# A change to a kernel

A Trainium2 kernel in Tile. Each change is traced through the code before it is run; then its result is given, and at the end why.

## The kernel

This version passes the check below. Parts that the changes do not touch are left out, as marked.

~~~python
import math
from contextlib import ExitStack
import concourse.bass as bass
import concourse.tile as tile
from concourse import mybir
from concourse.masks import make_identity, make_upper_triangular
from concourse._compat import with_exitstack
F32 = mybir.dt.float32
I32 = mybir.dt.int32
AF = mybir.ActivationFunctionType
OP = mybir.AluOpType
AX = mybir.AxisListType
PSUM = bass.MemoryType.PSUM
DRAM = bass.MemoryType.DRAM
DVE = mybir.EngineType.DVE
PE = mybir.EngineType.PE
P = 128
N = 3125
D = 256
KD = D // P
NT = 25
NP = NT * P
E = 50000
EP, EC = 125, 400
NB = 416
TB = 4
A_RBF, A_W, A_AT, A_FROM, AW = 0, 64, 65, 66, 67
B_EA, B_ONE, B_T, B_AT, B_FROM, BW = 0, 16, 17, 18, 19, 20
NEXP = 8
LOG2 = math.log(2.0)
BIG = 1.0e30
GROUP_BOUND = "a node tile's index is a sum of at most 24 comparisons"
BLOCKS = [(t, min(4, NT - t)) for t in range(0, NT, 4)]
CAP = math.ceil(1.25 * N / NEXP)
FLT_MAX = 3.4028234663852886e38
class Ctx:
    pass
def bcast(ap, n):
    return ap.rearrange("p (m o) -> p m o", o=1).to_broadcast([ap.shape[0], ap.shape[1], n])
def repeat(ap, n):
    return ap.rearrange("p (o m) -> p o m", o=1).to_broadcast([ap.shape[0], n, ap.shape[1]])
def load_rows(c, pool, src, name):
    n = src.shape[0]
    t = pool.tile([1, n], F32, name=name)
    c.nc.sync.dma_start(t, src.rearrange("(o n) -> o n", o=1))
    return t
def load_bcast(c, pool, src, name):
    n = src.shape[0]
    t = pool.tile([P, n], F32, name=name)
    c.nc.sync.dma_start(t, src.rearrange("(o n) -> o n", o=1).to_broadcast([P, n]))
    return t
def load_w(c, pool, src, name, **kw):
    k, n = src.shape
    p = min(k, P)
    t = pool.tile([p, k // p, n], F32, name=name, **kw)
    c.nc.sync.dma_start(t, src.rearrange("(c p) n -> p c n", p=p))
    return t
def load_cols(c, pool, ps, src, name):
    nc = c.nc
    flat = src if len(src.shape) == 1 else src.rearrange("e n -> (e n)")
    m = flat.shape[0] // P
    rows = pool.tile([m, P], F32, name=name + "_r")
    nc.sync.dma_start(rows, flat.rearrange("(m p) -> m p", p=P))
    pt = ps.tile([P, m], F32, name="pcols")
    nc.tensor.transpose(pt, rows, c.ident[:m, :m])
    t = pool.tile([P, m], F32, name=name)
    nc.vector.tensor_copy(t, pt)
    return t
def layernorm(c, residual):
    nc, tc = c.nc, c.tc
    with tc.tile_pool(name="ln", bufs=3) as wp, tc.tile_pool(name="ln1", bufs=1) as w1, tc.tile_pool(
        name="lnps", bufs=3, space=PSUM
    ) as pp:
        mv = w1.tile([P, NT, 2], F32, name="mv")
        for t in range(NT):
            st = wp.tile([P, 6], F32, name="st")
            nc.vector.bn_stats(st, c.x[:, t, :])
            nc.vector.bn_aggr(mv[:, t, :], st)
        rstd = w1.tile([P, NT], F32, name="rstd")
        root = nc.scalar.activation(rstd, mv[:, :, 1], AF.Sqrt, bias=c.eps[:, 0:1])
        nc.vector.reciprocal(rstd, rstd)
        for t in range(NT):
            y = wp.tile([P, D], F32, name="y")
            nc.vector.tensor_scalar(
                y, c.x[:, t, :], mv[:, t, 0:1], rstd[:, t : t + 1], op0=OP.subtract, op1=OP.mult
            )
            pt = pp.tile([P, KD, P], F32, name="pt")
            for k in range(KD):
                nc.tensor.transpose(pt[:, k, :], y[:, k * P : (k + 1) * P], c.ident)
            nc.scalar.copy(c.yT[:, :, t * P : (t + 1) * P], pt)
            if residual:
                nc.vector.tensor_add(c.x[:, t, :], c.x[:, t, :], y)
    return root
def dense(c, ps, t, w, brow=None):
    nc = c.nc
    for k in range(KD):
        nc.tensor.matmul(
            ps, c.yT[:, k, t * P : (t + 1) * P], w[:, k, :], start=(k == 0),
            stop=(k == KD - 1 and brow is None),
        )
    if brow is not None:
        nc.tensor.matmul(ps, c.ones[0:1, :], brow, start=False, stop=True)
def ssp(c, wp, out, ps, b, n):
    nc = c.nc
    a = wp.tile([P, 512], F32, name="ssp_a")
    nc.scalar.activation(a[:, :n], ps, AF.Abs, bias=b)
    nc.scalar.activation(a[:, :n], a[:, :n], AF.Exp, scale=-1.0)
    nc.scalar.activation(a[:, :n], a[:, :n], AF.Ln, bias=1.0)
    r = wp.tile([P, 512], F32, name="ssp_r")
    nc.vector.tensor_scalar(r[:, :n], ps, b, 0.0, op0=OP.add, op1=OP.max)
    nc.vector.scalar_tensor_tensor(out, r[:, :n], -LOG2, a[:, :n], op0=OP.add, op1=OP.add)
def groups_of(c, grp, b, n, engine):
    _, regs = c.nc.values_load_multi_w_load_instructions(
        grp[0:1, b : b + n], engines=[engine], min_val=0, max_val=NT - 1,
        skip_runtime_bounds_check_because=GROUP_BOUND,
    )
    return regs
def at(ap, reg):
    return ap[:, bass.ds(reg, 1), :].rearrange("p a d -> p (a d)")
def gather(c, out, table, idx):
    c.nc.gpsimd.indirect_dma_start(
        out=out, out_offset=None, in_=table, in_offset=bass.IndirectOffsetOnAxis(ap=idx, axis=0)
    )
def one_hot(c, out, to):
    c.nc.vector.tensor_scalar(out, c.iota, to, None, op0=OP.is_equal)
def edge_places(c, keep, cp, wp, pp, key, other, rec, width, grp):
    nc = c.nc
    ki = cp.tile([EP, EC], I32, name="ki")
    oi = cp.tile([EP, EC], I32, name="oi")
    nc.sync.dma_start(ki, key.rearrange("(p c) -> p c", p=EP))
    nc.sync.dma_start(oi, other.rearrange("(p c) -> p c", p=EP))
    pad = cp.tile([P, width], F32, name="pad")
# ... lines 133 to 135 left out
    rows = rec.rearrange("(t p) w -> p t w", p=P)
    for t0 in range(0, NB, NB // 4):
        nc.scalar.dma_start(rows[:, t0 : t0 + NB // 4, :], repeat(pad, NB // 4))
    ti = cp.tile([EP, EC], I32, name="ti")
    gf = cp.tile([EP, EC], F32, name="gf")
    lf = cp.tile([EP, EC], F32, name="lf")
    of = cp.tile([EP, EC], F32, name="of")
    nc.vector.tensor_single_scalar(ti, ki, 7, op=OP.logical_shift_right)
# ... lines 144 to 147 left out
    cnt = cp.tile([EP, NT], F32, name="cnt")
    for g in range(NT):
        m = wp.tile([EP, EC], F32, name="m")
        nc.vector.tensor_scalar(m, gf, float(g), None, op0=OP.is_equal)
        nc.vector.tensor_reduce(cnt[:, g : g + 1], m, AX.X, OP.add)
    tri = cp.tile([P, P], F32, name="tri")
    make_upper_triangular(nc, tri, val=1.0, diag=False)
    pre = pp.tile([EP, NT], F32, name="pre")
    nc.tensor.matmul(pre, tri[:EP, :EP], cnt, start=True, stop=True)
    tot = pp.tile([EP, NT], F32, name="tot")
    nc.tensor.matmul(tot, c.ones[:EP, :EP], cnt, start=True, stop=True)
    ni = cp.tile([EP, NT], I32, name="ni")
    nf = cp.tile([EP, NT], F32, name="nf")
    nc.vector.tensor_scalar_add(ni, tot, float(P - 1))
    nc.vector.tensor_single_scalar(ni, ni, 7, op=OP.logical_shift_right)
    nc.vector.tensor_copy(nf, ni)
    one = cp.tile([EP, EC], F32, name="one")
    nc.vector.memset(one, 1.0)
    first = cp.tile([EP, NT], F32, name="first")
    nc.vector.tensor_tensor_scan(first, one[:, :NT], nf, 0.0, op0=OP.mult, op1=OP.add)
    nc.vector.tensor_sub(first, first, nf)
    off = cp.tile([EP, NT], F32, name="off")
    nc.vector.scalar_tensor_tensor(off, first, float(P), pre, op0=OP.mult, op1=OP.add)
    nc.vector.tensor_scalar_add(off, off, -1.0)
    bi = cp.tile([1, NB], F32, name="bi")
    nc.gpsimd.iota(bi, pattern=[[1, NB]], base=0, channel_multiplier=0, allow_small_or_imprecise_dtypes=True)
    gr = cp.tile([1, NB], F32, name="gr")
# ... lines 175 to 178 left out
    pos = cp.tile([EP, EC], F32, name="pos")
    nc.vector.memset(pos, 0.0)
    for g in range(NT):
        m = wp.tile([EP, EC], F32, name="m")
        nc.vector.tensor_scalar(m, gf, float(g), None, op0=OP.is_equal)
        r = wp.tile([EP, EC], F32, name="r")
        nc.vector.tensor_tensor_scan(r, one, m, 0.0, op0=OP.mult, op1=OP.add)
        nc.vector.scalar_tensor_tensor(r, r, off[:, g : g + 1], m, op0=OP.add, op1=OP.mult)
        nc.vector.tensor_add(pos, pos, r)
    posi = keep.tile([EP, EC], I32, name="posi")
    nc.vector.tensor_copy(posi, pos)
    return posi, lf, of
def put_records(c, rec, rc, posi, group):
    nc, tc = c.nc, c.tc
    for j in range(posi.shape[1]):
        st = nc.gpsimd.indirect_dma_start(
            out=rec, out_offset=bass.IndirectOffsetOnAxis(ap=posi[:, j : j + 1], axis=0),
            in_=rc[:, j, :], in_offset=None,
        )
        tc.declare_no_dep(st.ins, group=group, reason="rows of other edges")
        tc.add_to_no_dep_group(group, st.ins)
def records_by_dst(c, I, keep):
    nc, tc = c.nc, c.tc
    CH = 8
    with tc.tile_pool(name="rb1", bufs=1) as cp, tc.tile_pool(name="rb", bufs=2) as wp, tc.tile_pool(
        name="rbps", bufs=1, space=PSUM
    ) as pp:
        posi, lf, of = edge_places(c, keep, cp, wp, pp, I["dst"], I["src"], c.rec_b, BW, c.grp_b)
# ... lines 207 to 209 left out
        atb = cp.tile([P, KD, P], F32, name="atb")
        nc.vector.tensor_copy(atb, bcast(at3, P))
        pv = pp.tile([P, P + 1], F32, name="pv")
# ... lines 213 to 216 left out
        v3 = cp.tile([P, P + 1], F32, name="v3")
        nc.vector.tensor_copy(v3, pv)
        ea128 = I["edge_attr_128"].rearrange("(p c) d -> p c d", p=EP)
        rc = keep.tile([EP, EC, BW], F32, name="rc")
# ... lines 221 to 226 left out
        for c0 in range(0, EC, CH):
            cs = slice(c0, c0 + CH)
            a3 = wp.tile([EP, CH, P], F32, name="a3")
            nc.sync.dma_start(a3, ea128[:, cs, :])
            nc.vector.tensor_mul(a3, a3, repeat(v3[:EP, :P], CH))
            tr = wp.tile([EP, CH], F32, name="tr")
# ... lines 233 to 235 left out
def l0_gnn(c, I):
    nc, tc = c.nc, c.tc
    CH = 20
    with tc.tile_pool(name="l0", bufs=1) as cp, tc.tile_pool(name="rbk", bufs=1) as bp:
# ... lines 240 to 246 left out
        with tc.tile_pool(name="ra1", bufs=1) as rp, tc.tile_pool(name="ra", bufs=2) as rw:
            wgt = rp.tile([EP, EC], F32, name="wgt")
            nc.sync.dma_start(wgt, I["edge_weight1"].rearrange("(p c) o -> p (c o)", p=EP))
            with tc.tile_pool(name="raps", bufs=1, space=PSUM) as pp:
                posi, lf, of = edge_places(c, rp, rp, rw, pp, I["src"], I["dst"], c.rec_a, AW, c.grp_a)
            root = layernorm(c, residual=True)
            with tc.tile_pool(name="l0ps0", bufs=2, space=PSUM) as pp:
                bf1 = load_cols(c, cp, pp, I["L0_gnn_bf1"], "bf1")
                bo1 = load_cols(c, cp, pp, I["L0_gnn_bo1"], "bo1")
                for t in range(NT):
                    ph = pp.tile([P, D], F32, name="ph")
                    dense(c, ph, t, w_in)
                    h = rw.tile([P, D], F32, name="h")
# ... lines 260 to 263 left out
            for c0 in range(0, EC, CH):
                cs = slice(c0, c0 + CH)
                rc = rw.tile([EP, CH, AW], F32, name="rc", bufs=3)
# ... lines 267 to 271 left out
        both = nc.scalar.preload_act_table_set("natural_log_exp_and_others")
        tc.add_manual_dep(
# ... lines 274 to 277 left out
        with tc.issue_after(both.ins), tc.tile_pool(name="l0a", bufs=1) as ap, tc.tile_pool(
            name="l0w", bufs=2
        ) as wp:
            acc = ap.tile([P, NT, D], F32, name="acc")
            nc.vector.memset(acc, 0.0)
            rows = c.rec_a.rearrange("(t p) w -> p t w", p=P)
            with tc.tile_pool(name="l0ps", bufs=2, space=PSUM) as pp:
                for b in range(0, NB, TB):
                    rb = wp.tile([P, TB, AW], F32, name="rb", bufs=4)
                    nc.sync.dma_start(rb, rows[:, b : b + TB, :])
                    idx = wp.tile([P, TB], I32, name="idx0", bufs=4)
# ... lines 289 to 291 left out
                    for j in range(TB):
                        g = wp.tile([P, D], F32, name="g0", bufs=12)
# ... lines 294 to 297 left out
                    pr = pp.tile([64, TB, P], F32, name="pr", bufs=1)
                    for j in range(TB):
                        nc.tensor.transpose(pr[:, j, :], rb[:, j, A_RBF : A_RBF + 64], c.ident)
                    rT = wp.tile([64, TB * P], F32, name="rT")
                    nc.scalar.copy(rT, pr.rearrange("p j e -> p (j e)"))
                    sT = wp.tile([P, KD, TB * P], F32, name="sT")
                    for k in range(KD):
                        p1 = pp.tile([P, TB * P], F32, name="p1")
                        nc.tensor.matmul(p1, wf1[:, 0, k * P : (k + 1) * P], rT, start=True, stop=True)
                        ssp(c, wp, sT[:, k, :], p1, bf1[:, k : k + 1], TB * P)
                    for j in range(TB):
                        p2 = pp.tile([P, D], F32, name="p2")
# ... lines 310 to 312 left out
                        msg = wp.tile([P, D], F32, name="msg0")
# ... lines 314 to 316 left out
                        oh = wp.tile([P, P], F32, name="oh0")
                        one_hot(c, oh, rb[:, j, A_AT : A_AT + 1])
                        p3 = pp.tile([P, D], F32, name="p3")
# ... lines 320 to 322 left out
            with tc.tile_pool(name="l0ps2", bufs=2, space=PSUM) as pp:
                for t0, nt in BLOCKS:
                    n = nt * P
                    mT = wp.tile([P, KD, 512], F32, name="mT")
                    for k in range(KD):
                        pt = pp.tile([P, 4, P], F32, name="ptm")
# ... lines 329 to 331 left out
                    sT = wp.tile([P, KD, 512], F32, name="sT")
                    for m in range(KD):
                        p1 = pp.tile([P, 512], F32, name="p1")
# ... lines 335 to 339 left out
                    for j in range(nt):
                        p2 = pp.tile([P, D], F32, name="p2")
# ... lines 342 to 345 left out
def logits_of(c, cp, w, brow, name):
    nc, tc = c.nc, c.tc
    lg = cp.tile([P, NT, NEXP], F32, name=name)
    with tc.tile_pool(name=name + "ps", bufs=1, space=PSUM) as pp:
        pl = pp.tile([P, NT, NEXP], F32, name="plg")
        for t in range(NT):
            dense(c, pl[:, t, :], t, w, brow)
        nc.vector.tensor_copy(lg, pl)
    return lg
def softmax8(c, cp, lg):
    nc = c.nc
    mx = cp.tile([P, NT], F32, name="mx")
    nc.vector.tensor_reduce(mx, lg, AX.X, OP.max)
    pr = cp.tile([P, NT, NEXP], F32, name="pr8")
    nc.vector.tensor_sub(pr, lg, bcast(mx, NEXP))
    nc.scalar.activation(pr, pr, AF.Exp)
    sm = cp.tile([P, NT], F32, name="sm")
    nc.vector.tensor_reduce(sm, pr, AX.X, OP.add)
    nc.vector.reciprocal(sm, sm)
    nc.vector.tensor_mul(pr, pr, bcast(sm, NEXP))
    return pr
def top8(c, cp, v):
    nc = c.nc
    mx = cp.tile([P, NT, NEXP], F32, name="top_v")
    ix = cp.tile([P, NT, NEXP], mybir.dt.uint32, name="top_i")
    for t in range(NT):
        nc.vector.max(mx[:, t, :], v[:, t, :])
        nc.vector.max_index(ix[:, t, :], mx[:, t, :], v[:, t, :])
    xf = cp.tile([P, NT, NEXP], F32, name="top_f")
    nc.vector.tensor_copy(xf, ix)
    return mx, xf
def one_hot8(c, cp, xf, r, name):
    nc = c.nc
    oh = cp.tile([P, NT, NEXP], F32, name=name)
    nc.vector.tensor_tensor(
        oh, repeat(c.iota[:, :NEXP], NT), xf[:, :, r : r + 1].to_broadcast([P, NT, NEXP]), OP.is_equal
    )
    return oh
def combine2(c, cp, xf, w0, w1):
    nc = c.nc
    comb = one_hot8(c, cp, xf, 0, "oh_a")
    ohb = one_hot8(c, cp, xf, 1, "oh_b")
    nc.vector.tensor_mul(comb, comb, bcast(w0, NEXP))
    nc.vector.tensor_mul(ohb, ohb, bcast(w1, NEXP))
    nc.vector.tensor_add(comb, comb, ohb)
    return comb
def add_biases(c, comb, b, name):
    nc, tc = c.nc, c.tc
    with tc.tile_pool(name=name, bufs=2) as wp, tc.tile_pool(name=name + "ps", bufs=2, space=PSUM) as pp:
        bt = wp.tile([NEXP, D], F32, name="bt", bufs=1)
        nc.sync.dma_start(bt, b)
        for t in range(NT):
            pt = pp.tile([NEXP, P], F32, name="pcT")
            nc.tensor.transpose(pt, comb[:, t, :], c.ident)
            cT = wp.tile([NEXP, P], F32, name="cT")
            nc.scalar.copy(cT, pt)
            pb = pp.tile([P, D], F32, name="pbT")
            nc.tensor.matmul(pb, cT, bt, start=True, stop=True)
            nc.vector.tensor_add(c.x[:, t, :], c.x[:, t, :], pb)
def hidden(c, pp, hT, w, inT, n, m, act):
    nc = c.nc
    ph = pp.tile([P, 512], F32, name="ph", bufs=3)
    kc = w.shape[1]
    for k in range(kc):
        nc.tensor.matmul(ph[:, :n], w[:, k, m * P : (m + 1) * P], inT[:, k, :], start=(k == 0), stop=(k == kc - 1))
    act(hT[:, m, :n], ph[:, :n])
def expert_out(c, pp, hT, w, t0, nt, comb, e):
    nc = c.nc
    kc = w.shape[1]
    for j in range(nt):
        po = pp.tile([P, D], F32, name="po", bufs=3)
        for k in range(kc):
            nc.tensor.matmul(po, hT[:, k, j * P : (j + 1) * P], w[:, k, :], start=(k == 0), stop=(k == kc - 1))
        xt = c.x[:, t0 + j, :]
        nc.vector.scalar_tensor_tensor(xt, po, comb[:, t0 + j, e : e + 1], xt, op0=OP.mult, op1=OP.add)
def moe(c, I, pre, comb, hid):
    nc, tc = c.nc, c.tc
    w1n, b1n, w2n, b2n = pre
    mc = hid // P
    add_biases(c, comb, I[b2n], "moeb")
    with tc.tile_pool(name="moe1", bufs=1) as cp, tc.tile_pool(name="moe", bufs=2) as wp, tc.tile_pool(
        name="moeps", bufs=2, space=PSUM
    ) as pp:
        b1 = load_cols(c, cp, pp, I[b1n], "b1c")
        for e in range(NEXP):
            w1 = load_w(c, wp, I[w1n][e], "ew1")
            w2 = load_w(c, wp, I[w2n][e], "ew2")
            for t0, nt in BLOCKS:
                n = nt * P
                hT = wp.tile([P, mc, 512], F32, name="hT")
                for m in range(mc):
                    bias = b1[:, e * mc + m : e * mc + m + 1]
                    hidden(
                        c, pp, hT, w1, c.yT[:, :, t0 * P : t0 * P + n], n, m,
                        lambda o, i, bias=bias: nc.scalar.activation(o, i, AF.Gelu, bias=bias),
                    )
                expert_out(c, pp, hT, w2, t0, nt, comb, e)
def l0_ffn(c, I):
    nc, tc = c.nc, c.tc
    layernorm(c, residual=True)
    with tc.tile_pool(name="f0", bufs=1) as cp:
        rwT = cp.tile([P, KD, NEXP], F32, name="rwT")
        with tc.tile_pool(name="f0ps", bufs=1, space=PSUM) as pp:
            rw = cp.tile([NEXP, D], F32, name="rw")
            nc.sync.dma_start(rw, I["L0_ffn_router_w"])
            for k in range(KD):
                pt = pp.tile([P, NEXP], F32, name="prw")
                nc.tensor.transpose(pt, rw[:, k * P : (k + 1) * P], c.ident[:NEXP, :NEXP])
                nc.vector.tensor_copy(rwT[:, k, :], pt)
        lg = logits_of(c, cp, rwT, None, "lg0")
        pr = softmax8(c, cp, lg)
        mx, xf = top8(c, cp, pr)
        s = cp.tile([P, NT], F32, name="s2")
        nc.vector.tensor_add(s, mx[:, :, 0], mx[:, :, 1])
        nc.vector.tensor_scalar_max(s, s, 1e-12)
        nc.vector.reciprocal(s, s)
        w0 = cp.tile([P, NT], F32, name="w0")
        w1 = cp.tile([P, NT], F32, name="w1")
        nc.vector.tensor_mul(w0, mx[:, :, 0], s)
        nc.vector.tensor_mul(w1, mx[:, :, 1], s)
        comb = combine2(c, cp, xf, w0, w1)
        moe(c, I, ("L0_ffn_w1", "L0_ffn_b1", "L0_ffn_w2", "L0_ffn_b2"), comb, D)
def running_softmax(c, wp, pp, heads, lg, grp, ohT, nm, mrun):
    nc = c.nc
    n = TB * heads
    pT = pp.tile([n, P], F32, name="plT", bufs=1)
    nc.tensor.transpose(pT, lg, c.ident)
    lT = wp.tile([n, P], F32, name="lT")
    nc.scalar.copy(lT, pT)
    per = 512 // (heads * P)
    mo = wp.tile([P, TB, heads], F32, name="mo")
    mn = wp.tile([P, TB, heads], F32, name="mn")
    tm = wp.tile([P, TB, heads], F32, name="tm")
    for j0 in range(0, TB, per):
        pb = pp.tile([P, per * heads, P], F32, name="pb")
        for j in range(j0, j0 + per):
            o = (j - j0) * heads
            nc.tensor.matmul(
                pb[:, o : o + heads, :], c.ident, repeat(nm[:, j, :], heads), start=True, stop=False
            )
            for h in range(heads):
                nc.tensor.matmul(
                    pb[:, o + h, :], c.sel[:n, j * heads + h, :], lT, start=False, stop=(h == heads - 1)
                )
        nc.vector.tensor_reduce(tm[:, j0 : j0 + per, :].rearrange("p j h -> p (j h)"), pb, AX.X, OP.max)
    pm = pp.tile([P, TB, heads], F32, name="pm", bufs=1)
    for j in range(TB):
        m = at(mrun, grp[j])
        nc.vector.tensor_copy(mo[:, j, :], m)
        nc.vector.tensor_tensor(mn[:, j, :], mo[:, j, :], tm[:, j, :], OP.max)
        nc.vector.tensor_copy(m, mn[:, j, :])
        nc.tensor.matmul(pm[:, j, :], ohT[:, j, :], mn[:, j, :], start=True, stop=True)
    sc = wp.tile([P, TB, heads], F32, name="sc")
    nc.vector.tensor_sub(sc, mo, mn)
    nc.scalar.activation(sc, sc, AF.Exp)
    p = wp.tile([P, TB, heads], F32, name="pexp")
    nc.vector.tensor_sub(p, lg.rearrange("p (j h) -> p j h", j=TB), pm)
    nc.vector.tensor_scalar_min(p, p, 0.0)
    nc.scalar.activation(p, p, AF.Exp)
    return p, sc
def edge_masks(c, wp, pp, to):
    nc = c.nc
    oh = wp.tile([P, TB, P], F32, name="oh")
    po = pp.tile([P, TB, P], F32, name="poh", bufs=1)
    for j in range(TB):
        one_hot(c, oh[:, j, :], to[:, j : j + 1])
        nc.tensor.transpose(po[:, j, :], oh[:, j, :], c.ident)
    ohT = wp.tile([P, TB, P], F32, name="ohT")
    nc.scalar.copy(ohT, po)
    nm = wp.tile([P, TB, P], F32, name="nm")
    nc.gpsimd.tensor_scalar(nm, ohT, -1.0, BIG, op0=OP.add, op1=OP.mult)
    return oh, ohT, nm
def l1_gnn(c, I):
    nc, tc = c.nc, c.tc
    H, C = 4, 64
    CW = C + 1
    HW = H * CW
    layernorm(c, residual=False)
    with tc.tile_pool(name="l1", bufs=1) as cp, tc.tile_pool(name="l1w", bufs=2) as wp:
        acc = cp.tile([P, NT, HW + 17], F32, name="acc")
        xl = cp.tile([P, NT, D], F32, name="xl")
        xr = cp.tile([P, NT, D], F32, name="xr")
        mrun = cp.tile([P, NT, H], F32, name="mrun")
# ... lines 529 to 536 left out
        bias = load_rows(c, cp, I["L1_gnn_bias"], "bias1")
        att = load_bcast(c, cp, I["L1_gnn_att"].rearrange("h c -> (h c)"), "att")
        def score(out, pe):
            s = wp.tile([P, D], F32, name="s1")
            nc.scalar.copy(s, pe)
            nc.vector.scalar_tensor_tensor(s, pe, 0.2, s, op0=OP.mult, op1=OP.max)
            nc.vector.tensor_mul(s, s, att)
            nc.vector.tensor_reduce(out, s.rearrange("p (h c) -> p h c", h=H), AX.X, OP.add)
        with tc.tile_pool(name="l1ps0", bufs=2, space=PSUM) as pp:
            for t in range(NT):
                pl = pp.tile([P, D], F32, name="pxl")
# ... lines 548 to 550 left out
                pr = pp.tile([P, D], F32, name="pxr")
                dense(c, pr, t, w_r, b_r)
                nc.scalar.copy(xr[:, t, :], pr)
        rows = c.rec_b.rearrange("(t p) w -> p t w", p=P)
        with tc.tile_pool(name="l1ps", bufs=1, space=PSUM) as pp:
            for b in range(0, NB, TB):
                bs = slice(b, b + TB)
                rb = wp.tile([P, TB, BW], F32, name="rb1", bufs=4)
# ... lines 559 to 564 left out
                g = wp.tile([P, TB, D], F32, name="g1", bufs=3)
# ... lines 566 to 568 left out
                pa = pp.tile([16, TB, P], F32, name="pea")
                for j in range(TB):
                    nc.tensor.transpose(pa[:, j, :], rb[:, j, B_EA : B_EA + 16], c.ident)
                eaT = wp.tile([16, TB, P], F32, name="eaT")
                nc.scalar.copy(eaT, pa)
                lg = wp.tile([P, TB * H], F32, name="lg1")
                for j in range(TB):
                    pe = pp.tile([P, D], F32, name="pe1", bufs=2)
# ... lines 577 to 581 left out
                msg = wp.tile([P, TB, H, CW], F32, name="msg1")
                nc.scalar.copy(msg[:, :, :, C], p)
                for j in range(TB):
# ... lines 585 to 587 left out
                    ps = pp.tile([P, HW + 17], F32, name="ps1")
# ... lines 589 to 596 left out
        lat = cp.tile([P, NT, 16], F32, name="lat")
        rcnt = cp.tile([P, NT], F32, name="rcnt")
# ... lines 599 to 603 left out
        own = cp.tile([P, NT, H], F32, name="own")
        with tc.tile_pool(name="l1ps2", bufs=2, space=PSUM) as pp:
            for t in range(NT):
                pa = pp.tile([16, P], F32, name="pla")
                nc.tensor.transpose(pa, lat[:, t, :], c.ident)
                la = wp.tile([16, P], F32, name="la")
                nc.scalar.copy(la, pa)
                pe = pp.tile([P, D], F32, name="pe2")
# ... lines 612 to 615 left out
            mn = cp.tile([P, NT, H], F32, name="mn1")
# ... lines 617 to 622 left out
            den = cp.tile([P, NT, H], F32, name="den")
# ... lines 624 to 628 left out
            for t in range(NT):
                z = wp.tile([P, H, C], F32, name="z1")
                nc.vector.tensor_mul(z, ah[:, t, :, :C], bcast(mrun[:, t, :], C))
                q = wp.tile([P, H, C], F32, name="q1")
# ... lines 633 to 636 left out
                pr = pp.tile([P, D], F32, name="pres")
# ... lines 638 to 640 left out
                ex = wp.tile([P, D], F32, name="ex1")
# ... lines 642 to 648 left out
def l1_ffn(c, I):
    nc, tc = c.nc, c.tc
    layernorm(c, residual=False)
    with tc.tile_pool(name="f1", bufs=1) as cp:
        wg = load_w(c, cp, I["L1_ffn_Wg"], "wg")
        bg = load_rows(c, cp, I["L1_ffn_bg"], "bg")
        lg = logits_of(c, cp, wg, bg, "lg1f")
        mx, xf = top8(c, cp, lg)
        ex = cp.tile([P, NT], F32, name="ex2")
        nc.vector.tensor_sub(ex, mx[:, :, 1], mx[:, :, 0])
        nc.scalar.activation(ex, ex, AF.Exp)
        w0 = cp.tile([P, NT], F32, name="w0")
        w1 = cp.tile([P, NT], F32, name="w1")
        nc.vector.tensor_scalar_add(w0, ex, 1.0)
        nc.vector.reciprocal(w0, w0)
        nc.vector.tensor_mul(w1, ex, w0)
        comb = combine2(c, cp, xf, w0, w1)
        moe(c, I, ("L1_ffn_W1", "L1_ffn_b1", "L1_ffn_W2", "L1_ffn_b2"), comb, 1024)
def aggregate(c, wp, pp, acc, table, f):
    nc = c.nc
    for b in range(0, NB, TB):
        grp = groups_of(c, c.grp_b, b, TB, DVE)
        for j in range(TB):
            g = wp.tile([P, f], F32, name=f"g2_{f}", bufs=8)
            gather(c, g, table, c.src[:, b + j : b + j + 1])
            oh = wp.tile([P, P], F32, name="oh2", bufs=3)
            one_hot(c, oh, c.dst[:, b + j : b + j + 1])
            ps = pp.tile([P, f], F32, name="pagg", bufs=4)
            nc.tensor.matmul(ps, oh, g, start=True, stop=True)
            a = at(acc, grp[j])
            nc.vector.tensor_add(a, a, ps)
def l2_gnn(c, I):
    nc, tc = c.nc, c.tc
    layernorm(c, residual=False)
    with tc.tile_pool(name="l2", bufs=1) as cp, tc.tile_pool(name="l2w", bufs=3) as wp, tc.tile_pool(
        name="l2ps", bufs=1, space=PSUM
    ) as pp:
        w1 = load_w(c, cp, I["L2_gnn_W1"], "gw1")
        w2 = load_w(c, cp, I["L2_gnn_W2"], "gw2")
        w3 = load_w(c, cp, I["L2_gnn_W3"], "gw3")
        w4 = load_w(c, cp, I["L2_gnn_W4"], "gw4")
        b1 = load_bcast(c, cp, I["L2_gnn_b1"], "gb1")
        b2 = load_bcast(c, cp, I["L2_gnn_b2"], "gb2")
        b3 = load_rows(c, cp, I["L2_gnn_b3"], "gb3")
        b4 = load_rows(c, cp, I["L2_gnn_b4"], "gb4")
        s1 = cp.tile([P, NT, 128], F32, name="s1")
        s2 = cp.tile([P, NT, 64], F32, name="s2")
        s3 = cp.tile([P, NT, 64], F32, name="s3")
        s4 = cp.tile([P, NT, 128], F32, name="s4")
        def put(table, s, t):
            nc.sync.dma_start(table[t * P : (t + 1) * P, :], s[:, t, :])
        def turned(v, f, name):
            pt = pp.tile([f, P], F32, name="ptT" + str(f), bufs=1)
            nc.tensor.transpose(pt, v, c.ident)
            vT = wp.tile([f, P], F32, name=name)
            nc.scalar.copy(vT, pt)
            return vT
        for t in range(NT):
            ps = pp.tile([P, 128], F32, name="pn", bufs=2)
# ... lines 708 to 711 left out
        for t in range(NT):
            dv = c.dinv[:, t : t + 1]
            h = wp.tile([P, 128], F32, name="h2")
# ... lines 715 to 717 left out
            ps = pp.tile([P, 128], F32, name="pn", bufs=2)
# ... lines 719 to 722 left out
        for t in range(NT):
            dv = c.dinv[:, t : t + 1]
            z = wp.tile([P, 64], F32, name="z2")
# ... lines 726 to 729 left out
        for t in range(NT):
            dv = c.dinv[:, t : t + 1]
            z = wp.tile([P, 64], F32, name="z2")
            nc.vector.tensor_scalar(z, s3[:, t, :], dv, None, op0=OP.mult)
            zT = turned(z, 64, "z2T")
            ps = pp.tile([P, 128], F32, name="pn", bufs=2)
# ... lines 736 to 740 left out
        for t in range(NT):
            h = wp.tile([P, 128], F32, name="h2")
            nc.vector.tensor_scalar(h, s4[:, t, :], c.dinv[:, t : t + 1], None, op0=OP.mult)
            hT = turned(h, 128, "h2T")
            ps = pp.tile([P, D], F32, name="pn", bufs=2)
# ... lines 746 to 748 left out
def l2_ffn(c, I):
    nc, tc = c.nc, c.tc
    layernorm(c, residual=False)
    with tc.tile_pool(name="f2", bufs=1) as cp:
# ... lines 753 to 755 left out
        comb = softmax8(c, cp, lg)
        add_biases(c, comb, I["L2_ffn_bo"], "f2b")
        with tc.tile_pool(name="f2w", bufs=2) as wp, tc.tile_pool(name="f2ps", bufs=2, space=PSUM) as pp:
            aff = []
            for i in ("1", "2"):
# ... lines 761 to 763 left out
                sc = cp.tile([P, NEXP * KD], F32, name="sc" + i)
# ... lines 765 to 767 left out
                sh = cp.tile([P, NEXP * KD], F32, name="sh" + i)
# ... lines 769 to 772 left out
            for e in range(NEXP):
# ... lines 774 to 776 left out
                for t0, nt in BLOCKS:
                    n = nt * P
                    src = c.yT[:, :, t0 * P : t0 * P + n]
                    for w, (sc, sh), name in ((w1, aff[0], "h1T"), (w2, aff[1], "h2T")):
                        hT = wp.tile([P, KD, 512], F32, name=name)
# ... lines 782 to 791 left out
def l3_gnn(c, I):
    nc, tc = c.nc, c.tc
    SW = D + 1
    layernorm(c, residual=False)
    with tc.tile_pool(name="l3", bufs=1) as cp, tc.tile_pool(name="l3w", bufs=2) as wp:
        acc = cp.tile([P, NT, SW], F32, name="acc")
        mrun = cp.tile([P, NT, 1], F32, name="mrun")
# ... lines 799 to 803 left out
        wnT = cp.tile([P, KD, D], F32, name="wnT")
        with tc.tile_pool(name="l3ps0", bufs=2, space=PSUM) as pp:
            for k in range(KD):
                pt = pp.tile([P, KD, P], F32, name="pwn")
# ... lines 808 to 810 left out
            for t in range(NT):
                ph = pp.tile([P, D], F32, name="ph3")
                dense(c, ph, t, wnT, bn)
                h = wp.tile([P, SW], F32, name="h3")
                nc.scalar.copy(h[:, :D], ph)
                q = wp.tile([P, D], F32, name="q3")
# ... lines 817 to 819 left out
        with tc.tile_pool(name="l3ps", bufs=2, space=PSUM) as pp:
            for b in range(0, NB, TB):
                grp = groups_of(c, c.grp_b, b, TB, DVE)
                g = wp.tile([P, TB, SW], F32, name="g3", bufs=3)
# ... lines 824 to 826 left out
                lg = wp.tile([P, TB], F32, name="lg3")
# ... lines 828 to 830 left out
                msg = wp.tile([P, TB, SW], F32, name="msg3")
                nc.scalar.copy(msg[:, :, D], p.rearrange("p j h -> p (j h)"))
                for j in range(TB):
                    nc.vector.tensor_scalar(msg[:, j, :D], g[:, j, :D], p[:, j, :], None, op0=OP.mult)
                    ps = pp.tile([P, SW], F32, name="ps3")
# ... lines 836 to 838 left out
        rd = cp.tile([P, NT], F32, name="rd3")
        nc.vector.tensor_scalar_add(rd, acc[:, :, D], 1e-16)
        nc.vector.reciprocal(rd, rd)
        for t in range(NT):
            o = wp.tile([P, D], F32, name="o3")
            nc.vector.tensor_scalar(o, acc[:, t, :D], rd[:, t : t + 1], 0.0, op0=OP.mult, op1=OP.max)
            nc.vector.tensor_add(c.x[:, t, :], c.x[:, t, :], o)
def l3_ffn(c, I, out):
    nc, tc = c.nc, c.tc
    HID = 1024
    MC = HID // P
    layernorm(c, residual=False)
    with tc.tile_pool(name="f3", bufs=1) as cp:
# ... lines 852 to 855 left out
        mx, xf = top8(c, cp, pr)
        oh = one_hot8(c, cp, xf, 0, "oh_a")
        real = cp.tile([P, 1], F32, name="real")
        nc.gpsimd.iota(real, pattern=[[0, 1]], base=(NT - 1) * P, channel_multiplier=1, allow_small_or_imprecise_dtypes=True)
        nc.vector.tensor_scalar(real, real, float(N), None, op0=OP.is_lt)
        nc.vector.tensor_scalar(oh[:, NT - 1, :], oh[:, NT - 1, :], real, None, op0=OP.mult)
        place = cp.tile([P, NT, NEXP], F32, name="place")
        with tc.tile_pool(name="f3ps0", bufs=1, space=PSUM) as pp:
            b1 = load_cols(c, cp, pp, I["L3_ffn_b1"], "b13")
            tri = cp.tile([P, P], F32, name="tri3")
            make_upper_triangular(nc, tri, val=1.0, diag=True)
            pc = pp.tile([P, NT, NEXP], F32, name="pc")
            nc.tensor.matmul(pc, tri, oh, start=True, stop=True)
            pt = pp.tile([P, NT, NEXP], F32, name="ptot")
            nc.tensor.matmul(pt, c.ones, oh, start=True, stop=True)
            tot = cp.tile([P, NT, NEXP], F32, name="tot3")
            nc.vector.tensor_copy(tot, pt)
            one = cp.tile([P, NT], F32, name="one3")
            nc.vector.memset(one, 1.0)
            run = cp.tile([P, NEXP, NT], F32, name="run3")
# ... lines 876 to 880 left out
        pos = cp.tile([P, NT], F32, name="pos3")
        nc.vector.tensor_reduce(pos, place, AX.X, OP.add)
        nc.vector.tensor_scalar_add(pos, pos, -1.0)
        kept = cp.tile([P, NT], F32, name="kept")
        nc.vector.tensor_scalar(kept, pos, float(CAP), None, op0=OP.is_lt)
        nc.vector.tensor_scalar(kept[:, NT - 1 :], kept[:, NT - 1 :], real, None, op0=OP.mult)
        base = cp.tile([P, NT], F32, name="base")
        nc.vector.tensor_scalar(base, xf[:, :, 0], float(CAP), None, op0=OP.mult)
        row = cp.tile([P, NT], F32, name="row")
        nc.vector.tensor_scalar(row, pos, float(CAP - 1), 0.0, op0=OP.min, op1=OP.max)
        nc.vector.tensor_add(row, row, base)
        rowi = cp.tile([P, NT], I32, name="rowi")
        nc.vector.tensor_copy(rowi, row)
        spare = cp.tile([P, NT], F32, name="spare")
        nc.gpsimd.iota(spare, pattern=[[P, NT]], base=NEXP * CAP, channel_multiplier=1, allow_small_or_imprecise_dtypes=True)
        to = cp.tile([P, NT], F32, name="to")
# ... lines 897 to 899 left out
        toi = cp.tile([P, NT], I32, name="toi")
        nc.vector.tensor_copy(toi, to)
        wt = cp.tile([P, NT], F32, name="wt")
        nc.vector.tensor_mul(wt, mx[:, :, 0], kept)
        with tc.tile_pool(name="f3w", bufs=2) as wp, tc.tile_pool(name="f3ps", bufs=2, space=PSUM) as pp:
            zero = cp.tile([P, 2 * D], F32, name="zero")
# ... lines 906 to 912 left out
            for t in range(NT):
                pt = pp.tile([P, D], F32, name="pyt")
                y = wp.tile([P, D], F32, name="y3", bufs=4)
# ... lines 916 to 925 left out
            for e in range(NEXP):
                w1 = load_w(c, wp, I["L3_ffn_w1"][e], "ew1")
                w2 = load_w(c, wp, I["L3_ffn_w2"][e], "ew2")
                b2 = wp.tile([1, D], F32, name="b23")
                nc.sync.dma_start(b2, I["L3_ffn_b2"][e : e + 1, :])
                bT = wp.tile([P, KD, CAP], F32, name="bT")
                for s, n in parts:
                    bx = wp.tile([P, D], F32, name="bx", bufs=4)
                    nc.sync.dma_start(bx[:n, :], c.buf[e * CAP + s : e * CAP + s + n, :])
                    pt = pp.tile([P, D], F32, name="pyt")
# ... lines 936 to 938 left out
                hT = wp.tile([P, MC, 512], F32, name="hT")
# ... lines 940 to 945 left out
                for s, n in parts:
                    po = pp.tile([P, D], F32, name="po")
# ... lines 948 to 950 left out
                    yo = wp.tile([P, D], F32, name="yo")
                    nc.vector.tensor_copy(yo[:n, :], po[:n, :])
                    nc.sync.dma_start(c.ybuf[e * CAP + s : e * CAP + s + n, :], yo[:n, :])
            big = cp.tile([P, 2, D], F32, name="big")
            nc.vector.memset(big[:, 0, :], 10000.0)
            nc.vector.memset(big[:, 1, :], -10000.0)
            for t in range(NT):
                v = wp.tile([P, D], F32, name="v3o", bufs=4)
# ... lines 959 to 963 left out
                m = wp.tile([P, D], I32, name="mask3")
# ... lines 965 to 974 left out
def gnn_ffn_kernel(ctx: ExitStack, tc: tile.TileContext, I, out: bass.AP):
# ... lines 976 to 978 left out
    dp = ctx.enter_context(tc.tile_pool(name="dram", bufs=1, space=DRAM))
    cp = ctx.enter_context(tc.tile_pool(name="const", bufs=1))
    c.rec_a = dp.tile([NB * P, AW], F32, name="rec_a")
    c.rec_b = dp.tile([NB * P, BW], F32, name="rec_b")
    c.tab0 = dp.tile([NP, D], F32, name="tab0")
    c.tab1 = dp.tile([NP, D], F32, name="tab1")
    c.tab2a = dp.tile([NP, 128], F32, name="tab2a")
    c.tab2b = dp.tile([NP, 64], F32, name="tab2b")
    c.tab2c = dp.tile([NP, 64], F32, name="tab2c")
    c.tab2d = dp.tile([NP, 128], F32, name="tab2d")
    c.tab3 = dp.tile([NP, D + 1], F32, name="tab3")
    c.buf = dp.tile([NEXP * CAP + NP, D], F32, name="buf")
    c.ybuf = dp.tile([NEXP * CAP, D], F32, name="ybuf")
    c.x = cp.tile([P, NT, D], F32, name="x")
    nc.gpsimd.memset(c.x[:, NT - 1, :], 0.0)
    last = (NT - 1) * P
    for t0 in range(0, NT - 1, 6):
# ... lines 996 to 999 left out
    c.ident = cp.tile([P, P], F32, name="ident")
    make_identity(nc, c.ident)
    c.iota = cp.tile([P, P], F32, name="iota")
    nc.gpsimd.iota(c.iota, pattern=[[1, P]], base=0, channel_multiplier=0, allow_small_or_imprecise_dtypes=True)
    c.ones = cp.tile([P, P], F32, name="ones")
    nc.vector.memset(c.ones, 1.0)
    c.eps = cp.tile([P, 2], F32, name="eps")
    nc.vector.memset(c.eps[:, 0:1], 1e-5)
    nc.vector.memset(c.eps[:, 1:2], 1e-3)
    c.sel = cp.tile([16, 16, P], F32, name="sel")
    nc.vector.tensor_copy(c.sel, bcast(c.ident[:16, :16], P))
    c.yT = cp.tile([P, KD, NP], F32, name="yT")
    c.grp_a = cp.tile([1, NB], I32, name="grp_a")
    c.grp_b = cp.tile([1, NB], I32, name="grp_b")
    c.src = cp.tile([P, NB], I32, name="src")
    c.dst = cp.tile([P, NB], F32, name="dst")
    c.te = cp.tile([P, NB], F32, name="te")
    c.dinv = cp.tile([P, NT], F32, name="dinv")
# ... lines 1018 to 1025 left out
def kernel(**inputs):
# ... lines 1027 to 1031 left out
    for name, value in inputs.items():
        a = _np.ascontiguousarray(value)
        arrays[f"in_{name}_dram"] = a
        args[name] = nc.dram_tensor(
            f"in_{name}_dram", a.shape, mybir.dt.from_np(a.dtype), kind="ExternalInput"
        ).ap()
    out = nc.dram_tensor("out_0_dram", (N, D), F32, kind="ExternalOutput").ap()
# ... lines 1039 to 1043 left out
~~~

## The check

Each version is built for the chip and then run in the instruction-level simulator with its race detector on. The run must end, and the outputs must be finite and agree with the reference within bounds. A version can fail by a data race, a semaphore race, a deadlock, NaN or inf, wrong values, a read of memory that it has not written, or a refusal by the build. The simulator fills memory that was never written with NaN and refuses most reads of bytes that still belong to an earlier tile. Tile gives a tile its slot at its first write; tiles of one tag take their slots in the order in which the code first writes them, while other ready work may be reordered; a deadlock over slots is found when the kernel is built. The race detector takes semaphore waits and drains, with what follows from them, as order. Queue order serves between TensorE's matmuls and transposes, except in the row-tile case below; on another engine it does not order a compute instruction's write after an earlier compute instruction's read, whatever the distance. It also counts as data races, when nothing orders them, two engines on one PSUM bank and 32-partition quadrant, reads included; two matmuls from different row tiles of one tiling mode into one bank and quadrant; and two Pool instructions in which different Q7 cores both read or both write the same 16 partitions, the cores being counted from each operand's start partition. A wait on an engine's compute instruction covers its earlier compute instructions. Most reads of SBUF or PSUM bytes last written under another tensor's name are refused, padding included.

## Change 1, to the kernel above

~~~diff
--- before.py
+++ after.py
@@ -14,6 +14,7 @@
 DRAM = bass.MemoryType.DRAM
 DVE = mybir.EngineType.DVE
 PE = mybir.EngineType.PE
+SPE = mybir.EngineType.SP
 P = 128
 N = 3125
 D = 256
@@ -27,6 +28,8 @@
 A_RBF, A_W, A_AT, A_FROM, AW = 0, 64, 65, 66, 67
 B_EA, B_ONE, B_T, B_AT, B_FROM, BW = 0, 16, 17, 18, 19, 20
 NEXP = 8
+ST = 256
+NS = (2 * N + NEXP * (ST - 1)) // ST
 LOG2 = math.log(2.0)
 BIG = 1.0e30
 GROUP_BOUND = "a node tile's index is a sum of at most 24 comparisons"
@@ -66,7 +69,7 @@
     t = pool.tile([P, m], F32, name=name)
     nc.vector.tensor_copy(t, pt)
     return t
-def layernorm(c, residual):
+def layernorm(c, residual, ys=None):
     nc, tc = c.nc, c.tc
     with tc.tile_pool(name="ln", bufs=3) as wp, tc.tile_pool(name="ln1", bufs=1) as w1, tc.tile_pool(
         name="lnps", bufs=3, space=PSUM
@@ -80,7 +83,7 @@
         root = nc.scalar.activation(rstd, mv[:, :, 1], AF.Sqrt, bias=c.eps[:, 0:1])
         nc.vector.reciprocal(rstd, rstd)
         for t in range(NT):
-            y = wp.tile([P, D], F32, name="y")
+            y = wp.tile([P, D], F32, name="y") if ys is None else ys[:, t, :]
             nc.vector.tensor_scalar(
                 y, c.x[:, t, :], mv[:, t, 0:1], rstd[:, t : t + 1], op0=OP.subtract, op1=OP.mult
             )
@@ -109,9 +112,9 @@
     r = wp.tile([P, 512], F32, name="ssp_r")
     nc.vector.tensor_scalar(r[:, :n], ps, b, 0.0, op0=OP.add, op1=OP.max)
     nc.vector.scalar_tensor_tensor(out, r[:, :n], -LOG2, a[:, :n], op0=OP.add, op1=OP.add)
-def groups_of(c, grp, b, n, engine):
+def groups_of(c, grp, b, n, engine, top=NT - 1):
     _, regs = c.nc.values_load_multi_w_load_instructions(
-        grp[0:1, b : b + n], engines=[engine], min_val=0, max_val=NT - 1,
+        grp[0:1, b : b + n], engines=[engine], min_val=0, max_val=top,
         skip_runtime_bounds_check_because=GROUP_BOUND,
     )
     return regs
@@ -381,14 +384,6 @@
         oh, repeat(c.iota[:, :NEXP], NT), xf[:, :, r : r + 1].to_broadcast([P, NT, NEXP]), OP.is_equal
     )
     return oh
-def combine2(c, cp, xf, w0, w1):
-    nc = c.nc
-    comb = one_hot8(c, cp, xf, 0, "oh_a")
-    ohb = one_hot8(c, cp, xf, 1, "oh_b")
-    nc.vector.tensor_mul(comb, comb, bcast(w0, NEXP))
-    nc.vector.tensor_mul(ohb, ohb, bcast(w1, NEXP))
-    nc.vector.tensor_add(comb, comb, ohb)
-    return comb
 def add_biases(c, comb, b, name):
     nc, tc = c.nc, c.tc
     with tc.tile_pool(name=name, bufs=2) as wp, tc.tile_pool(name=name + "ps", bufs=2, space=PSUM) as pp:
@@ -418,32 +413,141 @@
             nc.tensor.matmul(po, hT[:, k, j * P : (j + 1) * P], w[:, k, :], start=(k == 0), stop=(k == kc - 1))
         xt = c.x[:, t0 + j, :]
         nc.vector.scalar_tensor_tensor(xt, po, comb[:, t0 + j, e : e + 1], xt, op0=OP.mult, op1=OP.add)
-def moe(c, I, pre, comb, hid):
+def route(c, cp, xf):
+    nc, tc = c.nc, c.tc
+    oh = [one_hot8(c, cp, xf, r, "oh_" + "ab"[r]) for r in range(2)]
+    real = cp.tile([P, 1], F32, name="real")
+    nc.gpsimd.iota(real, pattern=[[0, 1]], base=(NT - 1) * P, channel_multiplier=1, allow_small_or_imprecise_dtypes=True)
+    nc.vector.tensor_scalar(real, real, float(N), None, op0=OP.is_lt)
+    for o in oh:
+        nc.vector.tensor_scalar(o[:, NT - 1, :], o[:, NT - 1, :], real, None, op0=OP.mult)
+    both = cp.tile([P, NT, NEXP], F32, name="both")
+    nc.vector.tensor_add(both, oh[0], oh[1])
+    place = cp.tile([P, NT, NEXP], F32, name="place")
+    tot = cp.tile([P, NT, NEXP], F32, name="rtot")
+    with tc.tile_pool(name="rtps", bufs=1, space=PSUM) as pp:
+        tri = cp.tile([P, P], F32, name="rtri")
+        make_upper_triangular(nc, tri, val=1.0, diag=True)
+        pc = pp.tile([P, NT, NEXP], F32, name="rpc")
+        nc.tensor.matmul(pc, tri, both, start=True, stop=True)
+        pt = pp.tile([P, NT, NEXP], F32, name="rpt")
+        nc.tensor.matmul(pt, c.ones, both, start=True, stop=True)
+        nc.vector.tensor_copy(tot, pt)
+        one = cp.tile([P, NT], F32, name="rone")
+        nc.vector.memset(one, 1.0)
+        run = cp.tile([P, NEXP, NT], F32, name="rrun")
+        for e in range(NEXP):
+            nc.vector.tensor_tensor_scan(run[:, e, :], one, tot[:, :, e], 0.0, op0=OP.mult, op1=OP.add)
+        nc.vector.tensor_sub(place, run.rearrange("p e t -> p t e"), tot)
+        nc.vector.tensor_add(place, place, pc)
+    ni = cp.tile([P, NEXP], I32, name="rni")
+    nf = cp.tile([P, NEXP], F32, name="rnf")
+    nc.vector.tensor_scalar_add(ni, run[:, :, NT - 1], float(ST - 1))
+    nc.vector.tensor_single_scalar(ni, ni, ST.bit_length() - 1, op=OP.logical_shift_right)
+    nc.vector.tensor_copy(nf, ni)
+    first = cp.tile([P, NEXP], F32, name="rfirst")
+    nc.vector.tensor_tensor_scan(first, one[:, :NEXP], nf, 0.0, op0=OP.mult, op1=OP.add)
+    nc.vector.tensor_sub(first, first, nf)
+    bi = cp.tile([1, NS], F32, name="rbi")
+    nc.gpsimd.iota(bi, pattern=[[1, NS]], base=0, channel_multiplier=0, allow_small_or_imprecise_dtypes=True)
+    ex = cp.tile([1, NS], F32, name="rex")
+    nc.vector.memset(ex, 0.0)
+    for e in range(1, NEXP):
+        nc.vector.scalar_tensor_tensor(ex, bi, first[0:1, e : e + 1], ex, op0=OP.is_ge, op1=OP.add)
+    exi = cp.tile([1, NS], I32, name="rexi")
+    nc.vector.tensor_copy(exi, ex)
+    base = cp.tile([P, NEXP], F32, name="rbase")
+    nc.vector.tensor_scalar(base, first, float(ST), -1.0, op0=OP.mult, op1=OP.add)
+    nc.vector.tensor_add(
+        place, place, base.rearrange("p (o e) -> p o e", o=1).to_broadcast([P, NT, NEXP])
+    )
+    spare = cp.tile([P, 2], F32, name="rspare")
+    nc.gpsimd.iota(spare, pattern=[[P, 2]], base=NS * ST, channel_multiplier=1, allow_small_or_imprecise_dtypes=True)
+    rows, to = [], []
+    for r in range(2):
+        sel = cp.tile([P, NT, NEXP], F32, name="rsel")
+        nc.vector.tensor_mul(sel, place, oh[r])
+        row = cp.tile([P, NT], F32, name=f"rrow{r}")
+        nc.vector.tensor_reduce(row, sel, AX.X, OP.add)
+        ri = cp.tile([P, NT], I32, name=f"rri{r}")
+        nc.vector.tensor_copy(ri, row)
+        last = cp.tile([P, 1], F32, name=f"rlast{r}")
+        sp = spare[:, r : r + 1]
+        nc.vector.tensor_sub(last, row[:, NT - 1 :], sp)
+        nc.vector.scalar_tensor_tensor(last, last, real, sp, op0=OP.mult, op1=OP.add)
+        ti = cp.tile([P, NT], I32, name=f"rti{r}")
+        nc.vector.tensor_copy(ti, ri)
+        nc.vector.tensor_copy(ti[:, NT - 1 :], last)
+        rows.append(ri)
+        to.append(ti)
+    return rows, to, exi
+def moe(c, I, pre, xf, w0, w1, ys, hid):
     nc, tc = c.nc, c.tc
     w1n, b1n, w2n, b2n = pre
     mc = hid // P
-    add_biases(c, comb, I[b2n], "moeb")
-    with tc.tile_pool(name="moe1", bufs=1) as cp, tc.tile_pool(name="moe", bufs=2) as wp, tc.tile_pool(
-        name="moeps", bufs=2, space=PSUM
-    ) as pp:
-        b1 = load_cols(c, cp, pp, I[b1n], "b1c")
-        for e in range(NEXP):
-            w1 = load_w(c, wp, I[w1n][e], "ew1")
-            w2 = load_w(c, wp, I[w2n][e], "ew2")
-            for t0, nt in BLOCKS:
-                n = nt * P
-                hT = wp.tile([P, mc, 512], F32, name="hT")
+    SR = ST // P
+    with tc.tile_pool(name="moe1", bufs=1) as cp:
+        rows, to, exi = route(c, cp, xf)
+        for t in range(NT):
+            for r in range(2):
+                st = nc.gpsimd.indirect_dma_start(
+                    out=c.tbuf, out_offset=bass.IndirectOffsetOnAxis(ap=to[r][:, t : t + 1], axis=0),
+                    in_=ys[:, t, :], in_offset=None,
+                )
+                tc.declare_no_dep(st.ins, group=pre[0], reason="rows of other entries")
+                tc.add_to_no_dep_group(pre[0], st.ins)
+        with tc.tile_pool(name="moeps0", bufs=1, space=PSUM) as pp:
+            b1 = load_cols(c, cp, pp, I[b1n], "b1c")
+        with tc.tile_pool(name="moe", bufs=2) as wp, tc.tile_pool(name="moeps", bufs=2, space=PSUM) as pp:
+            for b in range(NS):
+                (es,) = groups_of(c, exi, b, 1, SPE, NEXP - 1)
+                (ev,) = groups_of(c, exi, b, 1, DVE, NEXP - 1)
+                wa = wp.tile([P, KD, hid], F32, name="ew1")
+                wb = wp.tile([P, mc, D], F32, name="ew2")
+                b2 = wp.tile([P, D], F32, name="eb2")
+                nc.sync.dma_start(
+                    wa, I[w1n][bass.ds(es, 1)].rearrange("o (c p) n -> p (o c) n", p=P)
+                )
+                nc.sync.dma_start(
+                    wb, I[w2n][bass.ds(es, 1)].rearrange("o (c p) n -> p (o c) n", p=P)
+                )
+                nc.sync.dma_start(b2, I[b2n][bass.ds(es, 1)].to_broadcast([P, D]))
+                bc = wp.tile([P, mc], F32, name="eb1")
+                nc.vector.tensor_copy(bc, at(b1.rearrange("p (e m) -> p e m", m=mc), ev))
+                bT = wp.tile([P, KD, ST], F32, name="bT")
+                for s in range(SR):
+                    bx = wp.tile([P, D], F32, name="bx", bufs=4)
+                    r0 = b * ST + s * P
+                    nc.sync.dma_start(bx, c.tbuf[r0 : r0 + P, :])
+                    pt = pp.tile([P, KD, P], F32, name="pbx", bufs=2)
+                    for k in range(KD):
+                        nc.tensor.transpose(pt[:, k, :], bx[:, k * P : (k + 1) * P], c.ident)
+                    nc.vector.tensor_copy(bT[:, :, s * P : (s + 1) * P], pt)
+                hT = wp.tile([P, mc, ST], F32, name="hT")
                 for m in range(mc):
-                    bias = b1[:, e * mc + m : e * mc + m + 1]
                     hidden(
-                        c, pp, hT, w1, c.yT[:, :, t0 * P : t0 * P + n], n, m,
-                        lambda o, i, bias=bias: nc.scalar.activation(o, i, AF.Gelu, bias=bias),
+                        c, pp, hT, wa, bT, ST, m,
+                        lambda o, i, m=m, bc=bc: nc.scalar.activation(o, i, AF.Gelu, bias=bc[:, m : m + 1]),
                     )
-                expert_out(c, pp, hT, w2, t0, nt, comb, e)
+                for s in range(SR):
+                    po = pp.tile([P, D], F32, name="po", bufs=3)
+                    for m in range(mc):
+                        nc.tensor.matmul(po, hT[:, m, s * P : (s + 1) * P], wb[:, m, :], start=(m == 0), stop=(m == mc - 1))
+                    yo = wp.tile([P, D], F32, name="yo", bufs=4)
+                    nc.vector.tensor_add(yo, po, b2)
+                    r0 = b * ST + s * P
+                    nc.sync.dma_start(c.obuf[r0 : r0 + P, :], yo)
+            for t in range(NT):
+                for ri, w in zip(rows, (w0, w1)):
+                    v = wp.tile([P, D], F32, name="vr", bufs=8)
+                    gather(c, v, c.obuf, ri[:, t : t + 1])
+                    xt = c.x[:, t, :]
+                    nc.vector.scalar_tensor_tensor(xt, v, w[:, t : t + 1], xt, op0=OP.mult, op1=OP.add)
 def l0_ffn(c, I):
     nc, tc = c.nc, c.tc
-    layernorm(c, residual=True)
     with tc.tile_pool(name="f0", bufs=1) as cp:
+        ys = cp.tile([P, NT, D], F32, name="ys")
+        layernorm(c, residual=True, ys=ys)
         rwT = cp.tile([P, KD, NEXP], F32, name="rwT")
         with tc.tile_pool(name="f0ps", bufs=1, space=PSUM) as pp:
             rw = cp.tile([NEXP, D], F32, name="rw")
@@ -463,8 +567,7 @@
         w1 = cp.tile([P, NT], F32, name="w1")
         nc.vector.tensor_mul(w0, mx[:, :, 0], s)
         nc.vector.tensor_mul(w1, mx[:, :, 1], s)
-        comb = combine2(c, cp, xf, w0, w1)
-        moe(c, I, ("L0_ffn_w1", "L0_ffn_b1", "L0_ffn_w2", "L0_ffn_b2"), comb, D)
+        moe(c, I, ("L0_ffn_w1", "L0_ffn_b1", "L0_ffn_w2", "L0_ffn_b2"), xf, w0, w1, ys, D)
 def running_softmax(c, wp, pp, heads, lg, grp, ohT, nm, mrun):
     nc = c.nc
     n = TB * heads
@@ -648,8 +751,9 @@
         nc.vector.reciprocal(c.dinv, c.dinv)
 def l1_ffn(c, I):
     nc, tc = c.nc, c.tc
-    layernorm(c, residual=False)
     with tc.tile_pool(name="f1", bufs=1) as cp:
+        ys = cp.tile([P, NT, D], F32, name="ys")
+        layernorm(c, residual=False, ys=ys)
         wg = load_w(c, cp, I["L1_ffn_Wg"], "wg")
         bg = load_rows(c, cp, I["L1_ffn_bg"], "bg")
         lg = logits_of(c, cp, wg, bg, "lg1f")
@@ -662,8 +766,7 @@
         nc.vector.tensor_scalar_add(w0, ex, 1.0)
         nc.vector.reciprocal(w0, w0)
         nc.vector.tensor_mul(w1, ex, w0)
-        comb = combine2(c, cp, xf, w0, w1)
-        moe(c, I, ("L1_ffn_W1", "L1_ffn_b1", "L1_ffn_W2", "L1_ffn_b2"), comb, 1024)
+        moe(c, I, ("L1_ffn_W1", "L1_ffn_b1", "L1_ffn_W2", "L1_ffn_b2"), xf, w0, w1, ys, 1024)
 def aggregate(c, wp, pp, acc, table, f):
     nc = c.nc
     for b in range(0, NB, TB):
@@ -987,6 +1090,8 @@
     c.tab2c = dp.tile([NP, 64], F32, name="tab2c")
     c.tab2d = dp.tile([NP, 128], F32, name="tab2d")
     c.tab3 = dp.tile([NP, D + 1], F32, name="tab3")
+    c.tbuf = dp.tile([NS * ST + 2 * P, D], F32, name="tbuf")
+    c.obuf = dp.tile([NS * ST, D], F32, name="obuf")
     c.buf = dp.tile([NEXP * CAP + NP, D], F32, name="buf")
     c.ybuf = dp.tile([NEXP * CAP, D], F32, name="ybuf")
     c.x = cp.tile([P, NT, D], F32, name="x")
~~~

### Trace

1. The hunks, in order.
- `SPE`, `ST = 256`, `NS = (6250 + 2040) // 256 = 32`.
- `layernorm` may write `y` into the caller's `ys[:, t, :]`.
- `groups_of` gains `top`.
- `combine2` is removed, and so is the `add_biases` call in `moe`.
- New `route`: tiles in `moe1`, PSUM tags `rpc` and `rpt`, index tiles `rri*`, `rti*`, `rexi`.
- New `moe`: scatters into `c.tbuf`, loops over 32 blocks with PSUM tags `pbx`, `ph`, `po`, stores to `c.obuf`, gathers back into `c.x`.
- `l0_ffn` and `l1_ffn` allocate `ys` [128, 25, 256] and pass it on.
- New DRAM tiles: `tbuf` with 8448 rows, `obuf` with 8192 rows.

2. `ys`. The loop over t = 0..24 writes `ys[:, t, :]` with `tensor_scalar` before the transposes, the residual add and the scatter read it. All 25 slices are written under the name `ys`. It takes 25 × 256 × 4 = 25600 bytes per partition. `combine2` has no caller left in the printed code. `add_biases` still serves `l2_ffn`, and b2 in `moe` now comes through `tensor_add(yo, po, b2)`.

3. Counts in `route`. `real` is 3072 + p < 3125, which is true for p ≤ 52. The sum of `both` is therefore 2 × 3125 = 6250. `pc` is the inclusive count down the partitions, and `run - tot` is the count of earlier tiles. For a chosen entry, `place` is its 1-based rank within the expert. `rpc` and `rpt` hold 200 fp32 = 800 bytes each, under one bank, in separate tiles. `ni` is ceil(count / 256): `ST.bit_length() - 1` = 8. `first` is the exclusive prefix in blocks and `base = first × 256 - 1`, so row = first × 256 + rank - 1. Can the blocks exceed 32? The sum of ceilings is at most floor((6250 + 8 × 255) / 256) = 32, so every real row is below 8192.

4. `ex[b]` counts e in 1..7 with b ≥ first[e]. An empty expert shares `first` with the next one, and the count passes over it to the owner of the block. Blocks past the last used one get 7, which is within `NEXP - 1`. `rsel` has one slot, but each copy is consumed by `tensor_reduce` before the next is written, so no slot cycle forms. `one` and `run` live in `cp` and survive the close of `rtps`.

5. Padding rows. For t = 24 and p ≥ 53, `oh` is zero, so `row` = 0. `last = (row - sp) × real + sp` gives `sp` = 8192 + 128 r + p, at most 8447, inside `tbuf`. Are the scatter indices unique, as `declare_no_dep` claims? Real rows are distinct by rank, the two choices name different experts, and the spare rows differ by r and p. The group name `pre[0]` differs between layers, so layer 1's scatters keep their dependencies on layer 0's accesses.

6. Who writes `c.tbuf` before `nc.sync.dma_start(bx, c.tbuf[r0 : r0 + P, :])`? The tile is new in this diff, and the only printed writer is the scatter. It writes 50 × 128 = 6400 rows: 6250 below 8192 and 150 spare rows. The loop reads b = 0..31, s = 0..1, so r0 = 0, 128, …, 8064, which is all 8192 rows. That leaves 8192 - 6250 = 1942 rows read but never written, whatever the routing. They are the tail of each expert's last block plus any unused blocks. As an example, a count of 781 for expert 0 gives 4 blocks, with rows 781..1023 unwritten: b = 0..2 are clean, b = 3, s = 0 has 13 written rows and 115 unwritten, and s = 1 has none written. No fill of `tbuf` appears in the diff. The omitted lines 906 to 912 of `l3_ffn` predate `tbuf` and run later. The load in `l0_ffn` reads memory that nothing has written.

7. What follows from that read? Unwritten memory holds NaN, so, if nothing refuses the read, `bx` receives NaN rows. The Trainium skill, TensorE: Matmul & The Clock Gate, calls the transpose a matmul in transpose mode. Whether the simulator spreads NaN across `pt` there, the Trainium skill does not say. Either way, if no check stops the run, NaN columns enter `bT`, then `ph`, `Gelu`, `po`, `yo` and `obuf`. In `hidden` and in `po` each token column stays separate, so the NaN remains in padded rows. The gather uses `ri`, which names only real rows or row 0. Row 0 belongs to the first non-empty expert and is written. The final output can therefore stay finite, and the fault lies at the load and in the values on the way. The root event is the read of unwritten `tbuf` rows, and NaN is its consequence.

8. Does the build stop first on PSUM? Pool `moeps` holds `pbx` 2 × (256 fp32 = 1 KiB, one bank), `ph` 3 × one bank and `po` 3 × one bank, which makes 8 banks. `moeps0` and `rtps` are closed, and `f0ps` and the logits pool closed earlier. The Trainium skill, PSUM — Partial Sum Buffer, gives 8 banks, so the fit is exact.

9. SBUF for hid = 1024, in bytes per partition. `ew1` 2 × 8192, `ew2` 2 × 8192, `eb2` 2 × 1024, `bT` 2 × 2048, `bx` 4 × 1024, `hT` 2 × 8192, `yo` 4 × 1024 and `vr` 8 × 1024 total 71680. `ys` adds 25600, `x` and `yT` 51200, `sel` 8192, and the remaining small tiles about 25000. The total is near 180 KiB, below about 208 KiB by more than 5 KiB. Lines 1018 to 1025 of `gnn_ffn_kernel` are left out, and any pools they open are not counted.

10. Operands. `wa` source `[1, 256, hid]` rearranges to [128, 2, hid], and `wb` to [128, mc, 256]. Both match, on the sync queue with the register `es` loaded on SP. `bc` is copied on VectorE from `at(b1…, ev)` with a DVE register, shape [128, mc]. ScalarE then takes the static `bc[:, m : m + 1]`. `tensor_add(yo, po, b2)` has one PSUM input. GpSimd touches only SBUF and DRAM. `hidden` writes `ph[:, :256]` with `start` at k = 0. `exi` is written once, before the register loads.

11. Ordering of the DRAM accesses. The `bx` loads follow the scatters, and the gathers follow the `obuf` stores, through Tile's tile dependencies. All 64 `obuf` slices are stored, covering rows 0..8191 before any gather. The `iota` instructions on Pool write separate tiles.

12. Weighing. Index bounds, PSUM banks and SBUF space close, with the 8-bank fit being the tightest. A refusal of the register-indexed DMAs is possible but not shown by the printed lines. The certain fault on every schedule is the load of `c.tbuf` in layer 0's `moe`, where 1942 rows have no writer. It is met at the first partly filled block. The forecast is failure by a read of unwritten memory, with a report of NaN on the way as the second possibility.

Verdict before the run: it reads memory that it has not written, or goes out of bounds (chance of passing: 10 in 100).

### Result

The version produced NaN or inf.

~~~text
NonfiniteError: tbuf_69 has 22272 nan elements, 67.96875%
~~~

## Trying a fix

Step 6 found this. The message's 22272 NaN elements at 67.96875% fit one 128 × 256 `bx` load: 87 unwritten rows of `tbuf`, 41 scattered. A repair can write rows 0 to 8191 before the scatters; `moe` holds both. `obuf` is stored whole.

~~~diff
--- before.py
+++ after.py
@@ -487,4 +487,10 @@
     mc = hid // P
     SR = ST // P
+    with tc.tile_pool(name="moez", bufs=1) as zp:
+        zt = zp.tile([P, D], F32, name="mzero")
+        nc.vector.memset(zt, 0.0)
+        slots = c.tbuf.rearrange("(t p) d -> p t d", p=P)
+        for t0 in range(0, NS * SR, 16):
+            nc.scalar.dma_start(slots[:, t0 : t0 + 16, :], repeat(zt, 16))
     with tc.tile_pool(name="moe1", bufs=1) as cp:
         rows, to, exi = route(c, cp, xf)
~~~

Four DMAs of 16 row blocks zero all 8192 rows that the loop loads. They stand outside the scatters' no-dependency group, so the scatters wait for them, as the record scatters do for the `pad` fill in `edge_places`. The 1024-byte tile's pool closes before `moe1` opens, so the later peak does not grow. In layer 1 the fill must follow layer 0's loads, which Tile orders. Faults behind the first load, a race or wrong values, remain possible. Chance of passing: 83 in 100.

The patched version passed the check.

The run confirms that filling the 64 loaded row blocks before the scatters removes the NaN, and no second fault showed; it was not run on a chip. This cures the fault and keeps the change. The fill sits in `moe`, so it is repeated in layer 1, where `tbuf` already holds layer 0's finite rows.

## Why change 1 failed

The rule comes from the check: memory never written holds NaN, so whole blocks may be loaded only if every row in them has a writer. Before the change, `hidden` read `c.yT`, which `layernorm` fills for all 25 tiles, padding nodes included. Change 1 loads 8192 rows of `tbuf`, of which 1942 have no writer.

On a chip (not run) those rows would hold stale DRAM. The gathers fetch only written rows' results; whether a stale NaN spreads through the TensorE transpose is unsettled, and so is the harm.

The trace in hindsight. The forecast had the failure and its cause right, but not the kind of report: the verdict named a read of unwritten memory or an access out of bounds, and the run reported NaN, which step 12 ranked second. Step 6 decided it and holds. Step 7's path through `bT`, `ph`, `po` and `obuf` is not shown by the message, and its finite final output needs more than separate token columns: if the transpose spread NaN, written rows of a mixed slice would be tainted too. Step 9 rested on a guess, "about 25000", and on left-out lines of `gnn_ffn_kernel`. The pass of the patched version settles the 8-bank PSUM fit, the SBUF space and step 12's doubt about register-indexed DMAs. It does not test by itself step 5's claim that layer 1's scatters keep their dependencies on layer 0's accesses, because the patch puts a fill outside the group between layer 0's loads and those scatters. The verdict's out-of-bounds half had no step behind it: steps 3 to 5 keep every index in range.

To carry over. When a change scatters rows into a new DRAM buffer whose groups are padded to a block size and then loads whole blocks, count the rows written against the rows loaded and look for a fill of the difference before the first load.
